# Projection matmuls spread over the transpose groups with later drains, and the first chunk's state loads moved to another DMA queue

A Trainium2 kernel in raw Bass, reviewed for correctness before it was run.

## The reference

~~~python
import numpy as np
import jax
import jax.numpy as jnp
def _softmax(x, axis=-1):
    return jax.nn.softmax(x, axis=axis)
def _gelu(x):
    return jax.nn.gelu(x, approximate=True)
def _silu(x):
    return jax.nn.silu(x)
def _sigmoid(x):
    return jax.nn.sigmoid(x)
def _layernorm(x, axis=-1, eps=1e-05):
    m = jnp.mean(x, axis=axis, keepdims=True)
    v = jnp.var(x, axis=axis, keepdims=True)
    return (x - m) / jnp.sqrt(v + eps)
def _scatter_add(tgt, idx, src, axis=0):
    return tgt.at[idx].add(src)
def _segment_sum(src, seg, n):
    return jax.ops.segment_sum(src, seg, n)
kernel_name = 'mk_macaron_d1_jaxref_r2_dce682'
def setup_inputs(seed: int=0):
    np.random.seed(seed)
    _w = jnp.asarray
    def _L0_attn_setup():
        import jax, jax.numpy as jnp
        import numpy as np
        import math
        D_MODEL = 1024
        D_STATE = 16
        EXPAND = 2
        D_INNER = D_MODEL * EXPAND
        DT_RANK = math.ceil(D_MODEL / 16)
        BATCH, SEQ_LEN = (2, 256)
        key = jax.random.key(seed)
        ks = jax.random.split(key, 6)
        x = jax.random.normal(ks[0], (BATCH, SEQ_LEN, D_INNER), dtype=jnp.float32)
        A_log = jnp.log(jax.random.uniform(ks[1], (D_INNER, D_STATE), minval=0.5, maxval=16.0, dtype=jnp.float32))
        D = jnp.ones((D_INNER,), dtype=jnp.float32)
        x_proj_w = 0.02 * jax.random.normal(ks[2], (DT_RANK + 2 * D_STATE, D_INNER), dtype=jnp.float32)
        dt_init_std = DT_RANK ** (-0.5)
        dt_proj_w = jax.random.uniform(ks[3], (D_INNER, DT_RANK), minval=-dt_init_std, maxval=dt_init_std, dtype=jnp.float32)
        dt = jnp.exp(jax.random.uniform(ks[4], (D_INNER,), dtype=jnp.float32) * (math.log(0.1) - math.log(0.001)) + math.log(0.001))
        dt = jnp.clip(dt, 0.0001, None)
        dt_proj_b = dt + jnp.log(-jnp.expm1(-dt))
        return {'x': x, 'A_log': A_log, 'D': D, 'x_proj_w': x_proj_w, 'dt_proj_w': dt_proj_w, 'dt_proj_b': dt_proj_b}
    _L0_attn_in = _L0_attn_setup()
    def _L0_ffn_setup():
        import jax, jax.numpy as jnp
        import numpy as np
        N_STREAMS = 4
        DIM = 512
        SINKHORN_ITERS = 50
        SINKHORN_TAU = 0.1
        RMS_EPS = 1.1920929e-07
        def sinkhorn_log(logits, num_iters=SINKHORN_ITERS, tau=SINKHORN_TAU):
            Z = logits / tau
            u0 = jnp.zeros(Z.shape[:-1], Z.dtype)
            v0 = jnp.zeros_like(u0)
            def step(carry, _):
                u, v = carry
                u = -jax.nn.logsumexp(Z + v[..., None, :], axis=-1)
                v = -jax.nn.logsumexp(Z + u[..., :, None], axis=-2)
                return ((u, v), None)
            (u, v), _ = jax.lax.scan(step, (u0, v0), None, length=num_iters)
            return jnp.exp(Z + u[..., :, None] + v[..., None, :])
        key = jax.random.key(seed)
        ks = jax.random.split(key, 6)
        B, T = (4, 1024)
        n, C = (N_STREAMS, DIM)
        wd = n * C
        x = jax.random.normal(ks[0], (B, T, wd), dtype=jnp.float32)
        W_res = 0.01 * jax.random.normal(ks[1], (n * n, wd), dtype=jnp.float32)
        W_pre = 0.01 * jax.random.normal(ks[2], (n, wd), dtype=jnp.float32)
        W_post = 0.01 * jax.random.normal(ks[3], (n, wd), dtype=jnp.float32)
        H_res_base = jnp.full((n, n), -0.5, dtype=jnp.float32)
        H_res_base = H_res_base.at[jnp.arange(n), jnp.arange(n)].set(0.0)
        H_pre_base = jnp.zeros((n,), dtype=jnp.float32).at[0].set(1.0)
        H_post_base = jnp.zeros((n,), dtype=jnp.float32)
        gate = jnp.array([5.0], dtype=jnp.float32)
        W_branch = 1.0 / np.sqrt(C) * jax.random.normal(ks[4], (C, C), dtype=jnp.float32)
        return {'x': x, 'W_res': W_res, 'W_pre': W_pre, 'W_post': W_post, 'H_res_base': H_res_base, 'H_pre_base': H_pre_base, 'H_post_base': H_post_base, 'gate': gate, 'W_branch': W_branch}
    _L0_ffn_in = _L0_ffn_setup()
    _d = {'L0_attn_x': _L0_attn_in['x'], 'L0_attn_A_log': _L0_attn_in['A_log'], 'L0_attn_D': _L0_attn_in['D'], 'L0_attn_x_proj_w': _L0_attn_in['x_proj_w'], 'L0_attn_dt_proj_w': _L0_attn_in['dt_proj_w'], 'L0_attn_dt_proj_b': _L0_attn_in['dt_proj_b'], 'L0_ffn_W_res': _L0_ffn_in['W_res'], 'L0_ffn_W_pre': _L0_ffn_in['W_pre'], 'L0_ffn_W_post': _L0_ffn_in['W_post'], 'L0_ffn_H_res_base': _L0_ffn_in['H_res_base'], 'L0_ffn_H_pre_base': _L0_ffn_in['H_pre_base'], 'L0_ffn_H_post_base': _L0_ffn_in['H_post_base'], 'L0_ffn_gate': _L0_ffn_in['gate'], 'L0_ffn_W_branch': _L0_ffn_in['W_branch']}
    _x0 = _d['L0_attn_x']
    _d['L0_attn_x'] = jax.random.normal(jax.random.fold_in(jax.random.key(seed), 1), (2, 2048, 2048), dtype=_x0.dtype)
    del _x0
    return _d
def reference(L0_attn_x, L0_attn_A_log, L0_attn_D, L0_attn_x_proj_w, L0_attn_dt_proj_w, L0_attn_dt_proj_b, L0_ffn_W_res, L0_ffn_W_pre, L0_ffn_W_post, L0_ffn_H_res_base, L0_ffn_H_pre_base, L0_ffn_H_post_base, L0_ffn_gate, L0_ffn_W_branch):
    def _L0_attn_ref(x, A_log, D, x_proj_w, dt_proj_w, dt_proj_b):
        import jax, jax.numpy as jnp
        import numpy as np
        import math
        D_MODEL = 1024
        D_STATE = 16
        EXPAND = 2
        D_INNER = D_MODEL * EXPAND
        DT_RANK = math.ceil(D_MODEL / 16)
        BATCH, SEQ_LEN = (2, 256)
        A = -jnp.exp(A_log)
        xp = jnp.einsum('bld,rd->blr', x, x_proj_w)
        dt_in = xp[..., :DT_RANK]
        B = xp[..., DT_RANK:DT_RANK + D_STATE]
        C = xp[..., DT_RANK + D_STATE:]
        dt = jax.nn.softplus(jnp.einsum('blr,dr->bld', dt_in, dt_proj_w) + dt_proj_b)
        dA = jnp.exp(dt[..., None] * A)
        dBx = dt[..., None] * B[:, :, None, :] * x[..., None]
        def step(h, inp):
            dA_t, dBx_t, C_t = inp
            h = dA_t * h + dBx_t
            y = jnp.einsum('bdn,bn->bd', h, C_t)
            return (h, y)
        h0 = jnp.zeros((x.shape[0], D_INNER, D_STATE), dtype=x.dtype)
        _, ys = jax.lax.scan(step, h0, (jnp.moveaxis(dA, 1, 0), jnp.moveaxis(dBx, 1, 0), jnp.moveaxis(C, 1, 0)))
        y = jnp.moveaxis(ys, 0, 1) + D * x
        return y
    def _L0_ffn_ref(x, W_res, W_pre, W_post, H_res_base, H_pre_base, H_post_base, gate, W_branch):
        import jax, jax.numpy as jnp
        import numpy as np
        N_STREAMS = 4
        DIM = 512
        SINKHORN_ITERS = 50
        SINKHORN_TAU = 0.1
        RMS_EPS = 1.1920929e-07
        def sinkhorn_log(logits, num_iters=SINKHORN_ITERS, tau=SINKHORN_TAU):
            Z = logits / tau
            u0 = jnp.zeros(Z.shape[:-1], Z.dtype)
            v0 = jnp.zeros_like(u0)
            def step(carry, _):
                u, v = carry
                u = -jax.nn.logsumexp(Z + v[..., None, :], axis=-1)
                v = -jax.nn.logsumexp(Z + u[..., :, None], axis=-2)
                return ((u, v), None)
            (u, v), _ = jax.lax.scan(step, (u0, v0), None, length=num_iters)
            return jnp.exp(Z + u[..., :, None] + v[..., None, :])
        B, T, nC = x.shape
        n = N_STREAMS
        C = nC // n
        x_norm = x * jax.lax.rsqrt(jnp.mean(x * x, axis=-1, keepdims=True) + RMS_EPS)
        H_res_logits = (x_norm @ W_res.T).reshape(B, T, n, n) + H_res_base
        H_pre_logits = x_norm @ W_pre.T + H_pre_base
        H_post_logits = x_norm @ W_post.T + H_post_base
        H_res = sinkhorn_log(H_res_logits)
        H_pre = jax.nn.softmax(H_pre_logits, axis=-1)
        H_post = jax.nn.softmax(H_post_logits, axis=-1)
        g = jax.nn.sigmoid(gate)[0]
        I = jnp.eye(n, dtype=H_res.dtype)
        H_res = (1.0 - g) * I + g * H_res
        x_streams = x.reshape(B, T, n, C)
        x_pre = jnp.einsum('btnc,btn->btc', x_streams, H_pre)
        y = x_pre @ W_branch
        x_mixed = jnp.einsum('btij,btjc->btic', H_res, x_streams)
        y_distributed = jnp.einsum('btc,btn->btnc', y, H_post)
        return (x_mixed + y_distributed).reshape(B, T, nC)
    x = L0_attn_x
    x = x + 0.5 * _L0_ffn_ref(_layernorm(x, axis=-1), L0_ffn_W_res, L0_ffn_W_pre, L0_ffn_W_post, L0_ffn_H_res_base, L0_ffn_H_pre_base, L0_ffn_H_post_base, L0_ffn_gate, L0_ffn_W_branch)
    x = x + _L0_attn_ref(_layernorm(x, axis=-1), L0_attn_A_log, L0_attn_D, L0_attn_x_proj_w, L0_attn_dt_proj_w, L0_attn_dt_proj_b)
    x = x + 0.5 * _L0_ffn_ref(_layernorm(x, axis=-1), L0_ffn_W_res, L0_ffn_W_pre, L0_ffn_W_post, L0_ffn_H_res_base, L0_ffn_H_pre_base, L0_ffn_H_post_base, L0_ffn_gate, L0_ffn_W_branch)
    return x
_drawn_inputs = setup_inputs
def setup_inputs(seed=0):
    import zlib
    import numpy as np
    out = dict(_drawn_inputs(seed))
    spreads = {'L0_attn_D': (1.0, 0.2), 'L0_ffn_H_post_base': (0.0, 0.8)}
    factors = {}
    for name, (base, spread) in spreads.items():
        noise = np.random.default_rng([zlib.crc32(name.encode()), seed]).standard_normal(out[name].shape)
        drawn = base * np.exp(spread * noise) if base else spread * noise
        out[name] = jnp.asarray(drawn.astype(out[name].dtype))
    for name, factor in factors.items():
        out[name] = (out[name] * factor).astype(out[name].dtype)
    return out
~~~

## The kernel before

This version passed the check below.

Parts that the change does not touch are left out, as marked.

~~~python
from contextlib import ExitStack
import concourse.bass as bass
from concourse import mybir
F32 = mybir.dt.float32
ALU = mybir.AluOpType
ACT = mybir.ActivationFunctionType
AX = mybir.AxisListType
P = 128
BATCH, SEQ, D = 2, 2048, 2048
TOKENS = BATCH * SEQ
STREAMS = 4
W = D // STREAMS
KB = W // P
DT = D // P
TPR = P // STREAMS
Q = 4
GT = Q * TPR
G = 8
R = G * Q
BLOCKS = TOKENS // (G * GT)
GH = 2 * G
HALVES = TOKENS // (GH * GT)
RING = 4
S = 16
RANK = 64
NP = RANK + 2 * S
NL = 24
T = 512
CHUNKS = TOKENS // T
CPB = SEQ // T
LN_EPS = 1e-5
RMS_EPS = 1.1920929e-07
TAU_INV = 10.0
ITERS_PER_ABSORB = 7
ABSORBS = 7
ASKS = 6 + 2 * ABSORBS
ABSORB_STEPS = 12 * ITERS_PER_ABSORB - 3
STEPS = 22 + ABSORB_STEPS * ABSORBS
EXP_AND_LN = "natural_log_exp_and_others"
ONE, TWO = 1, 2
C_IDENT = 0
C_HALF = C_IDENT + P
C_SEL = C_HALF + 8
C_STREAM = C_SEL + Q * P
C_TOKEN = C_STREAM + STREAMS
C_COLS = C_TOKEN + TPR
class Memory:
    def __init__(self, nc, ctx, tag):
        self.nc, self.ctx, self.tag = nc, ctx, tag
    def sb(self, name, shape):
        return self.ctx.enter_context(self.nc.sbuf_tensor(f"{self.tag}_{name}", shape, F32))
    def ps(self, name, shape):
        return self.ctx.enter_context(self.nc.psum_tensor(f"{self.tag}_{name}", shape, F32))
def signals(nc, ctx, tag, names, pairs=("stored",)):
    s = {n: ctx.enter_context(nc.semaphore(f"{tag}_{n}")) for n in names}
    for n in pairs:
        s[n] = [ctx.enter_context(nc.semaphore(f"{tag}_{n}{h}")) for h in range(2)]
# ... lines 58 to 75 left out
CALLS = BLOCKS + 1
def row_statistics(nc, e, m, s, rows, b, rms, half=None):
    V = nc.vector
    call = half if half is not None else b + 1
    begin, end = (0, G) if half is None else (half * G // 2, (half + 1) * G // 2)
    with e.Fori(begin // 2, end // 2, 1) as gg:
        for h in range(2):
            e.wait_ge(s["loaded"][h], 16 + (b * (G // 2) + gg + 1) * 16)
            for q in range(Q):
                r = (gg * 2 + h) * Q + q
                V.bn_stats(m.bn[:, bass.ds(r, 1), :], rows[:, bass.ds((b % 2) * R + r, 1), :]).then_inc(s["bn"], 1)
    e.wait_ge(s["bn"], b * R + end * Q)
    c = Chain(e, s["stat"], call * (28 if rms else 20))
# ... lines 89 to 106 left out
    V.tensor_scalar(m.ve[:, :], m.var8[:, :], 1.0 / D, LN_EPS, ALU.mult, ALU.add).then_inc(s["ve"], 1)
    e.wait_ge(s["pow"], (call * 2 if rms else call) + 1)
    if rms:
        c.then(V.tensor_scalar(m.var8[:, :], m.var8[:, :], 1.0 / D, None, ALU.mult))
# ... lines 111 to 133 left out
def load_groups(sp, s, rows, src):
# ... lines 135 to 143 left out
    with sp.Fori(G, BLOCKS * G // 2, 1) as i:
        for h in range(2):
            sp.wait_ge(s["tp_full"], (i * 2 + h - 2 * G + 1) * KB)
            load(i * 2 + h, h)
def rows_of(x, n):
# ... lines 149 to 167 left out
def pool_roots(nc, e, m, s, call, rms):
    e.wait_ge(s["ve"], (call * 2 if rms else call) + 1)
    nc.gpsimd.tensor_tensor(m.pow1[:, :], m.ve[:, :], m.minus_half, ALU.pow).then_inc(s["pow"], 1)
    if rms:
        e.wait_ge(s["ve"], call * 2 + 2)
        nc.gpsimd.tensor_tensor(m.pow2[:, :], m.msq[:, :], m.minus_half, ALU.pow).then_inc(s["pow"], 1)
def wait_for_row(e, s, n, early):
    e.wait_ge(s["row"], 1 if early else n // G + 2)
def ffn_program(nc, tag, s, src, dst, consts, w_logit, base, gate, w_branch):
    with ExitStack() as ctx:
        m = Memory(nc, ctx, tag)
        V, A, PE, POOL = nc.vector, nc.scalar, nc.tensor, nc.gpsimd
# ... lines 180 to 219 left out
        def _(sp):
            sp.dma_start(const[:, :], consts).then_inc(s["const"], 16)
            sp.dma_start(wl[:, :, :], w_logit).then_inc(s["weights"], 16)
            sp.dma_start(wb[:, :, :], w_branch).then_inc(s["weights"], 16)
            sp.dma_start(base_b[:, :], base.partition_broadcast(P)).then_inc(s["weights"], 16)
            sp.dma_start(gate_b[:, :], gate.partition_broadcast(P)).then_inc(s["weights"], 16)
            load_groups(sp, s, xh, src)
            def load_again(n, h):
# ... lines 228 to 242 left out
        def _(pool):
# ... lines 244 to 246 left out
            def build_pre(n, h, half):
                pool.wait_ge(s["coef"], half + 1)
                pool.wait_ge(s["xp_full"], n + 1)
                POOL.tensor_tensor(
                    pre_blk[:, h, :, :], bcast(token_mask.unsqueeze(1), [P, Q, TPR]),
                    bcast(m5[:, :, bass.ds(n, 1), 4], [P, Q, TPR]), ALU.mult).then_inc(s["pre_blk"], 1)
            def build_mix(n, h):
                pool.wait_ge(s["blk_free"], n + 1)
# ... lines 255 to 259 left out
                POOL.tensor_tensor(
                    post_blk[:, h, :, :], bcast(ident.unsqueeze(2), [P, P, 4]),
                    bcast(h_post[:, bass.ds(n, 1), :], [P, P, 4]), ALU.mult).then_inc(s["post_blk"], 1)
            build_pre(0, 0, 0)
            for half in range(HALVES):
# ... lines 265 to 275 left out
        def _(pe):
# ... lines 277 to 281 left out
            def logits(half):
                for g in range(GH + 1):
                    n = half * GH + g
                    if g < GH:
                        pe.wait_ge(s["norm"], n * Q + Q)
                        for k in range(KB):
                            pe.wait_ge(s["xT_in"], n * KB + k + 1)
                            for q in range(Q):
                                mm = PE.transpose(tp[k][:, q * P:(q + 1) * P],
                                                  xh[:, g * Q + q, k * P:(k + 1) * P], ident)
                            mm.then_inc(s["tp_full"], 1)
                    if g >= 1:
                        pe.wait_ge(s["xT_in"], KB + n * KB)
                        pe.wait_ge(s["lg_in"], n)
                        for d in range(DT):
                            mm = PE.matmul(lp[:, :], xT[:, (g - 1) % 2, d, :], wl[:, d, :],
                                           start=(d == 0), stop=(d == DT - 1))
                        mm.then_inc(s["logits"], 1)
            def coefficients_to_rows(half):
                pe.wait_ge(s["h5"], half + 1)
# ... lines 302 to 305 left out
            def mix(half):
                def pre_mix(n):
# ... lines 308 to 312 left out
                    for k in range(KB):
                        for q in range(Q):
                            mm = PE.matmul(xp[:, k * GT + q * TPR:k * GT + (q + 1) * TPR],
                                           rows[:, r + q, k * P:(k + 1) * P], pre_blk[:, n % 2, q, :],
                                           start=True, stop=True)
                    mm.then_inc(s["xp_full"], 1)
                def branch(n):
                    pe.wait_ge(s["xpT_in"], ONE + n + 1)
                    pe.wait_ge(s["y_in"], n + 1)
                    for k in range(KB):
                        mm = PE.matmul(yp[:, :], xpT[:, k * GT:(k + 1) * GT], wb[:, k, :],
                                       start=(k == 0), stop=(k == KB - 1))
                    mm.then_inc(s["y_full"], 1)
                def mix_rows(n, q):
                    rows, r = slot_rows(n)
# ... lines 328 to 355 left out
        def _(act):
# ... lines 357 to 367 left out
            def transposed(n, h):
                act.wait_ge(s["logits"], n + 1)
                for k in range(KB):
                    act.wait_ge(s["tp_full"], n * KB + k + 1)
                    A.activation(xT[:, h, k::KB, :],
                                 tp[k][:, :].rearrange("p (n j) -> p j n", j=STREAMS),
                                 ACT.Copy).then_inc(s["xT_in"], 1)
            def logits_in(n):
                act.wait_ge(s["logits"], TWO + n + 1)
                A.activation(lg[:, bass.ds(n, 1), :], lp[:, :].unsqueeze(1), ACT.Copy).then_inc(s["lg_in"], 1)
            def normalise_group(n, early=False):
                wait_for_row(act, s, n, early)
                for q in range(Q):
                    normalise(nc, m, xh[:, bass.ds((n % GH) * Q + q, 1), :], n * Q + q).then_inc(s["norm"], 1)
            def pair(n, first=False, begin=False, end=False):
                early = begin and first and n == 0
                if begin:
# ... lines 385 to 418 left out
            def mixed(n, h, half, last=False, ahead=True):
# ... lines 420 to 422 left out
                for q in range(Q):
# ... lines 424 to 426 left out
                    A.activation(rows[:, bass.ds(r + q, 1), :], op[q % 2][:, :].unsqueeze(1), ACT.Identity,
                                 bias=m.row[:, 0, bass.ds(n * Q + q, 1)]).then_inc(s["o_out"], 1)
                    if q < 2 and half == 0 and ahead:
                        normalise_again(n + 2, h, 2 * q)
# ... lines 431 to 433 left out
                act.wait_ge(s["stored"][h], (n // 2 + 1) * 16)
                act.dma_start(rows_of(dst, n), rows[:, bass.ds(r, Q), :]).then_inc(s["stored"][h], 16)
            for b in range(BLOCKS // 2):
                pair(b * G, first=(b == 0), begin=True)
# ... lines 438 to 475 left out
        def _(dve):
# ... lines 477 to 485 left out
            g4, g4_part = [P, GH, 4, 4], [P, GH // 2, 4, 4]
            def part(h):
                return slice(h * GH // 2, (h + 1) * GH // 2)
            def by_row(t):
# ... lines 490 to 494 left out
            def weights_of(half):
# ... lines 496 to 525 left out
                def absorb(a):
                    dve.wait_ge(s["given"], half * ASKS + 6 + a * 2)
                    ca = Chain(dve, s["sink"], half * STEPS + first + a * ABSORB_STEPS)
                    for i in range(ITERS_PER_ABSORB):
                        if i:
                            ca.both(lambda h: V.tensor_tensor(
                                by_row(tmp)[:, part(h)], by_row(pr)[:, part(h)],
                                bcast(uv[:, 1, part(h), :].unsqueeze(2), g4_part), ALU.mult))
                        ca.both(lambda h: V.tensor_reduce(sm[:, part(h), :], by_row(tmp if i else pr)[:, part(h)],
                                                          AX.X, ALU.add))
                        ca.both(lambda h: V.reciprocal(uv[:, 0, part(h), :], sm[:, part(h), :]))
                        ca.both(lambda h: V.tensor_tensor(
                            by_row(tmp)[:, part(h)], by_row(pr)[:, part(h)],
                            bcast(uv[:, 0, part(h), :].unsqueeze(3), g4_part), ALU.mult))
                        ca.both(lambda h: V.tensor_reduce(sm[:, part(h), :], by_col(tmp)[:, part(h)],
                                                          AX.X, ALU.add))
                        if i < ITERS_PER_ABSORB - 1:
                            ca.both(lambda h: V.reciprocal(uv[:, 1, part(h), :], sm[:, part(h), :]))
                    ca.wait()
                    V.reciprocal(uv[:, 1, :, :], sm[:, :, :]).then_inc(s["ask"], 1)
                    dve.wait_ge(s["given"], half * ASKS + 6 + a * 2 + 1)
                    ca.then(V.tensor_tensor(by_row(z), by_row(z), over(luv[:, 0, :, :]), ALU.add))
                    V.tensor_tensor(by_row(z), by_row(z), bcast(luv[:, 1, :, :].unsqueeze(2), g4),
                                    ALU.add).then_inc(s["ask"], 1)
                    assert ca.steps == ABSORB_STEPS, ca.steps
                if half == 0:
# ... lines 552 to 554 left out
                    with dve.Fori(2, ABSORBS, 1) as a:
                        absorb(a)
                else:
                    with dve.Fori(0, ABSORBS, 1) as a:
                        absorb(a)
# ... lines 560 to 565 left out
                for q in range(Q):
                    dve.wait_ge(s["rp_full"], half * Q + q + 1)
                    c.then(V.tensor_tensor(rep[:, :, :], rp[:, :].rearrange("p (n j) -> p n j", j=4),
                                           bcast(stream_mask.unsqueeze(1), [P, GH * 5, 4]), ALU.mult))
                    dve.sem_inc(s["rp_free"], 1)
                    c.then(V.tensor_reduce(m5[:, q, groups, :].rearrange("p g i -> p (g i)"),
# ... lines 572 to 575 left out
                c.then(V.tensor_tensor(mh, mh, bcast(
                    ms.rearrange("p (g q) -> p q g", q=Q).unsqueeze(3), [P, Q, GH, 5]), ALU.mult))
                c.then(V.scalar_tensor_tensor(dsc[:, :], ms, i_half[:, 0:1], std, ALU.mult, ALU.add))
                c.then(V.tensor_tensor(dm[:, :, :, :],
                                       bcast(dsc[:, :].rearrange("p (g q) -> p q g", q=Q).unsqueeze(3), [P, Q, GH, 4]),
                                       bcast(stream_mask.unsqueeze(1).unsqueeze(1), [P, Q, GH, 4]), ALU.mult))
                mx = m5[:, :, groups, 0:4]
                V.tensor_tensor(mx, mx, dm[:, :, :, :], ALU.add).then_inc(s["coef"], 1)
                assert asked == 5 and c.steps == STEPS, (asked, c.steps)
            first_block_statistics(nc, dve, m, s, xh, True)
            with dve.Fori(1, BLOCKS - 1, 1) as b:
                row_statistics(nc, dve, m, s, xh, b, True)
            for half in range(HALVES):
                weights_of(half)
FFN_SIGNALS = ["const", "weights", "coef", "blk_free", "pre_blk", "mix_blk", "post_blk", "norm", "norm_again",
               "tp_full", "xT_in", "logits", "lg_in", "h5", "rp_free", "rp_full", "xp_full", "xpT_in",
               "y_full", "y_in", "o_full", "o_out", "gate", "ask", "given", "setup", "sink",
               "zeroed", "bn", "stat", "ve", "pow", "row"]
def project_program(nc, tag, s, src, normed, projected, consts, w_proj):
    with ExitStack() as ctx:
        m = Memory(nc, ctx, tag)
        V, A, PE = nc.vector, nc.scalar, nc.tensor
        const = m.sb("const", [P, C_SEL])
        ident = const[:, C_IDENT:C_IDENT + P]
        m.minus_half = const[:, C_HALF:C_HALF + 8]
        statistics_buffers(m)
        xh = m.sb("xh", [P, 2 * R, W])
        wp = m.sb("wp", [P, DT, NP])
        CG = T // GT
        xT = m.sb("xT", [P, DT, 2, T])
        proj = m.sb("proj", [NP, T])
        tp = [m.ps(f"tp{i}", [P, W]) for i in range(4)]
        pp = [m.ps(f"pp{i}", [NP, T]) for i in range(2)]
        block = ctx.enter_context(nc.Block())
        FOUR = len(tp)
        @block.sync
        def _(sp):
            sp.dma_start(const[:, :], consts[:, 0:C_SEL]).then_inc(s["const"], 16)
            sp.dma_start(wp[:, :, :], w_proj).then_inc(s["weights"], 16)
            load_groups(sp, s, xh, src)
        @block.gpsimd
        def _(pool):
            pool.wait_ge(s["const"], 16)
            with pool.Fori(0, CALLS, 1) as call:
                pool_roots(nc, pool, m, s, call, False)
        @block.vector
        def _(dve):
            dve.wait_ge(s["const"], 16)
            first_block_statistics(nc, dve, m, s, xh, False)
            with dve.Fori(1, BLOCKS, 1) as b:
                row_statistics(nc, dve, m, s, xh, b, False)
        @block.tensor
        def _(pe):
            pe.wait_ge(s["const"], 16)
            pe.wait_ge(s["weights"], 16)
            def project_chunk(c):
                pe.wait_ge(s["xT_in"], FOUR + (c + 1) * CG * KB)
                pe.wait_ge(s["proj_in"], c + 1)
                for d in range(DT):
                    mm = PE.matmul(pp[c % 2][:, :], wp[:, d, :], xT[:, d, c % 2, :],
                                   start=(d == 0), stop=(d == DT - 1))
                mm.then_inc(s["proj_full"], 1)
            for b in range(BLOCKS):
                for g in range(G):
                    n = b * G + g
                    pe.wait_ge(s["norm"], n * Q + Q)
                    for k in range(KB):
                        pe.wait_ge(s["xT_in"], n * KB + k + 1)
                        for q in range(Q):
                            mm = PE.transpose(tp[k][:, q * P:(q + 1) * P],
                                              xh[:, (b % 2) * R + g * Q + q, k * P:(k + 1) * P], ident)
                        mm.then_inc(s["tp_full"], 1)
                    if g % CG == 0 and n:
                        project_chunk(n // CG - 1)
            project_chunk(CHUNKS - 1)
        @block.scalar
        def _(act):
            act.sem_inc(s["xT_in"], FOUR)
            act.sem_inc(s["proj_in"], TWO)
            act.sem_inc(s["stored"][0], 16)
            act.sem_inc(s["stored"][1], 16)
            act.sem_inc(s["sent"], 16)
            def normalise_group(n, early=False):
                wait_for_row(act, s, n, early)
                for q in range(Q):
                    normalise(nc, m, xh[:, bass.ds((n % (2 * G)) * Q + q, 1), :],
                              n * Q + q).then_inc(s["norm"], 1)
            def projected_chunk(c, h):
                act.wait_ge(s["proj_full"], c + 1)
                act.wait_ge(s["sent"], (c + 1) * 16)
                A.activation(proj[:, :], pp[h][:, :], ACT.Copy).then_inc(s["proj_in"], 1)
                act.wait_ge(s["proj_in"], TWO + c + 1)
                act.dma_start(projected[:, bass.ts(c, T)], proj[:, :]).then_inc(s["sent"], 16)
            def block_of_chunks(b, first=False):
                normalise_group(b * G, first)
                normalise_group(b * G + 1, first)
                for h in range(2):
                    c = b * 2 + h
                    for g in range(CG):
                        n = c * CG + g
                        if h * CG + g + 2 < G:
                            normalise_group(n + 2, first and n + 2 < G // 2)
                        for k in range(KB):
                            act.wait_ge(s["tp_full"], n * KB + k + 1)
                            if g == 0 and k == 0:
                                act.wait_ge(s["stored"][h], (b + 1) * 16)
                                act.wait_ge(s["proj_in"], c + 1)
                            A.activation(xT[:, k::KB, h, g * GT:(g + 1) * GT],
                                         tp[k][:, :].rearrange("p (n j) -> p j n", j=STREAMS),
                                         ACT.Copy).then_inc(s["xT_in"], 1)
                        if g == 2 and not (first and h == 0):
                            projected_chunk(c - 1, 1 - h)
                    act.wait_ge(s["xT_in"], FOUR + (c + 1) * CG * KB)
                    act.dma_start(normed[bass.ts(c, DT * P), :].rearrange("(d p) t -> p d t", p=P),
                                  xT[:, :, h, :]).then_inc(s["stored"][h], 16)
            block_of_chunks(0, first=True)
            with act.Fori(1, BLOCKS, 1) as b:
                block_of_chunks(b)
            projected_chunk(CHUNKS - 1, 1)
            for h in range(2):
                act.wait_ge(s["stored"][h], 16 + 16 * BLOCKS)
            act.wait_ge(s["sent"], 16 + 16 * CHUNKS)
PROJECT_SIGNALS = ["const", "weights", "norm", "tp_full", "xT_in", "proj_full", "proj_in", "sent",
                   "zeroed", "bn", "stat", "ve", "pow", "row"]
C_CHAN = S + 2
PE_STATES = (5, 10, 15)
DVE_STATES = tuple(n for n in range(S) if n not in PE_STATES)
NPE, NDVE = len(PE_STATES), len(DVE_STATES)
HSLOTS = 8
GSLOTS = 4
ASLOTS = 3
SCAN_CREDIT = 4
PIECE = 2 * S // (DT // 2)
B_LOADS = 16 * (S // PIECE)
C_LOADS = 16 * (1 + S // PIECE)
K = CHUNKS * DT
def scan_program(nc, tag, s, x_in, normed, projected, x_out, consts, channels, w_dt, keep):
    with ExitStack() as ctx:
        m = Memory(nc, ctx, tag)
        V, A, PE, POOL = nc.vector, nc.scalar, nc.tensor, nc.gpsimd
        ident = m.sb("ident", [P, P])
        keep_sb = m.sb("keep", [P, K])
        bc = m.sb("bc", [P, 2, 2 * S, T])
        dt_in = m.sb("dt_in", [RANK, 2, T])
        xn = m.sb("xn", [P, 2, T])
        x_blk = m.sb("x_blk", [P, 2, T // P, P])
        chan = m.sb("chan", [P, 2, C_CHAN])
        wdt = m.sb("wdt", [RANK, 2, P])
        neg_a = m.sb("neg_a", [P, 2, S])
        rl, ln1p = (m.sb(n, [P, T]) for n in ("rl", "ln1p"))
        neg_dt = m.sb("neg_dt", [P, 2, T])
        diag_d = m.sb("diag_d", [P, 2, P])
        h_last = m.sb("h_last", [P, DT, S])
        h_first = m.sb("h_first", [P, 2, S])
        bx = m.sb("bx", [P, ASLOTS, T])
        hs = m.sb("hs", [P, HSLOTS, T])
        ch = m.sb("ch", [P, GSLOTS, T])
        y_sb = m.sb("y_sb", [P, T])
        o_sb = m.sb("o_sb", [P, 2, T // P, P])
        decay_sb = m.sb("decay_sb", [P, T])
        u_sb = m.sb("u_sb", [P, T])
        u_time = m.sb("u_time", [P, T // P, P])
        b_diag = m.sb("b_diag", [P, 2, NPE, T // P, P])
        decay = [m.ps(f"decay{i}", [P, T]) for i in range(ASLOTS)]
        u = m.ps("u", [P, T])
        acc = [m.ps(f"acc{i}", [P, T]) for i in range(2)]
        bx_pe = m.ps("bx_pe", [P, T])
        dt_raw = turned = turned_u = m.ps("work", [P, T])
        block = ctx.enter_context(nc.Block())
        x_tok = x_in.rearrange("(n j) c -> n (j c)", j=STREAMS)
        out_tok = x_out.rearrange("(n j) c -> n (j c)", j=STREAMS)
        def token_block(x, k):
            return x[bass.ds((k // DT) * T, T), bass.ds((k % DT) * P, P)].rearrange("(a p) c -> p a c", p=P)
        def ring_slot(n):
            return DVE_STATES.index(n) % ASLOTS
        def slot_used(k, n):
            i = DVE_STATES.index(n)
            last = DVE_STATES[i - ASLOTS] if i >= ASLOTS else max(
                v for v in DVE_STATES if ring_slot(v) == i) - S
            return SCAN_CREDIT + k * S + last + 1
        def pe_used(k, n):
            j = PE_STATES.index(n)
            return SCAN_CREDIT + k * S + (PE_STATES[j - 1] if j else PE_STATES[-1] - S) + 1
        @block.sync
        def _(sp):
            def load(k, h):
                sp.wait_ge(s["diag"], k + 1)
                sp.dma_start(chan[:, h, :], channels[bass.ts(k % DT, P), :]).then_inc(s["params"][h], 16)
                sp.dma_start(wdt[:, h, :], w_dt[bass.ts(k % DT, RANK), :]).then_inc(s["params"][h], 16)
                sp.wait_ge(s["skip"], k + 1)
                sp.dma_start(xn[:, h, :], normed[bass.ts(k, P), :]).then_inc(s["xn"][h], 16)
                sp.wait_ge(s["turned"], k + 1)
                sp.dma_start(x_blk[:, h, :, :], token_block(x_tok, k)).then_inc(s["x_blk"][h], 16)
            def load_dt_in(c):
                sp.dma_start(dt_in[:, bass.ds(c % 2, 1), :],
                             projected[0:RANK, bass.ts(c, T)].unsqueeze(1)).then_inc(s["chunk"], 16)
            def load_states(c, i, signal):
                sp.dma_start(bc[:, bass.ds(c % 2, 1), bass.ds(i * PIECE, PIECE), :],
                             projected[bass.ds(RANK + i * PIECE, PIECE), bass.ts(c, T)]
                             .unsqueeze(0).unsqueeze(0).partition_broadcast(P)).then_inc(signal, 16)
            sp.dma_start(ident[:, :], consts[:, C_IDENT:C_IDENT + P]).then_inc(s["const"], 16)
            sp.dma_start(keep_sb[:, :], keep).then_inc(s["const"], 16)
            load_dt_in(0)
            for i in range(DT // 2):
                load_states(0, i, s["b"] if i < DT // 4 else s["chunk"])
            with sp.Fori(0, CHUNKS - 1, 1) as c:
                for h in range(2):
                    load(c * DT + h, h)
                sp.wait_ge(s["b"], (c + 1) * B_LOADS)
                sp.wait_ge(s["chunk"], c * C_LOADS + C_LOADS)
                sp.wait_ge(s["scaled"], HSLOTS + c * DT * S)
                load_dt_in(c + 1)
                load_states(c + 1, 0, s["b"])
                for first, signal in ((1, s["b"]), (DT // 4, s["chunk"])):
                    with sp.Fori(first, DT // 4 * (1 if first == 1 else 2), 1) as i:
                        for h in range(2):
                            load(c * DT + i * 2 + h, h)
                        load_states(c + 1, i, signal)
            with sp.Fori(0, DT // 2, 1) as i:
                for h in range(2):
                    load((CHUNKS - 1) * DT + i * 2 + h, h)
        @block.scalar
        def _(act):
            act.preload_act_table_set(EXP_AND_LN)
            act.sem_inc(s["diag"], TWO)
            act.sem_inc(s["y_in"], ONE)
            act.sem_inc(s["u_in"], ONE)
            act.sem_inc(s["stored"][0], 16)
            act.sem_inc(s["stored"][1], 16)
            def softplus_abs(k, h):
                act.wait_ge(s["params"][h], (k // 2) * 32 + 32)
                A.activation(neg_a[:, h, :], chan[:, h, 0:S], ACT.Exp).then_inc(s["neg_a"], 1)
                act.wait_ge(s["dt_raw"], k + 1)
                act.wait_ge(s["neg_dt"], k + 1)
                A.activation(ln1p[:, :], dt_raw[:, :], ACT.Abs, bias=chan[:, h, S + 1:S + 2]).then_inc(s["soft"], 1)
            def softplus_relu(k, h):
                A.activation(rl[:, :], dt_raw[:, :], ACT.Relu, bias=chan[:, h, S + 1:S + 2]).then_inc(s["dt_read"], 1)
            def softplus_exp(k):
                act.wait_ge(s["soft"], k * 3 + 1)
                A.activation(ln1p[:, :], ln1p[:, :], ACT.Exp, scale=-1.0).then_inc(s["soft"], 1)
            def softplus_log(k):
                act.wait_ge(s["soft"], k * 3 + 2)
                A.activation(ln1p[:, :], ln1p[:, :], ACT.Ln, bias=1.0).then_inc(s["soft"], 1)
            def make_diag(k, h):
                act.wait_ge(s["skip"], k + 1)
                A.activation(diag_d[:, h, :], ident[:, :], ACT.Copy, scale=chan[:, h, S:S + 1]).then_inc(s["diag"], 1)
            def make_first(k, h, saved):
                act.wait_ge(s["state"], saved)
                A.activation(h_first[:, h, :], h_last[:, bass.ds(k % DT, 1), :].rearrange("p a n -> p (a n)"),
                             ACT.Copy, scale=keep_sb[:, bass.ds(k, 1)]).then_inc(s["first"], 1)
            def copy_u(k):
                act.wait_ge(s["u"], k + 1)
                act.wait_ge(s["u_turned"], k + 1)
                A.activation(u_sb[:, :], u[:, :], ACT.Copy).then_inc(s["u_in"], 1)
            def copy_turned_u(k):
                act.wait_ge(s["u_turned"], ONE + k + 1)
                act.wait_ge(s["bx_pe"], ONE + k * NPE)
                A.activation(u_time[:, :, :].rearrange("p a c -> p (a c)"), turned_u[:, :],
                             ACT.Copy).then_inc(s["u_time"], 1)
            def step(k, h, first=False, last=False):
                act.wait_ge(s["neg_a"], k + 1)
                act.wait_ge(s["neg_dt"], ONE + k + 1)
                for n in range(S):
                    if n in PE_STATES:
                        act.wait_ge(s["scan"], pe_used(k, n))
                        out = decay_sb
                    else:
                        act.wait_ge(s["scan"], slot_used(k, n))
                        out = decay[ring_slot(n)]
                    A.activation(out[:, :], neg_dt[:, h, :], ACT.Exp,
                                 scale=neg_a[:, h, n:n + 1]).then_inc(s["decay"], 1)
                    if n == 3:
                        copy_turned_u(k)
                    if n == 6 and not first:
                        copy_sum(k - 1, 1 - h)
                    if n == 8 and not last:
                        softplus_abs(k + 1, 1 - h)
                    if n == 9 and not last:
                        softplus_relu(k + 1, 1 - h)
                    if n == 10 and not last:
                        softplus_exp(k + 1)
                    if n == 11 and not last:
                        softplus_log(k + 1)
                    if n == 12 and not last:
                        make_diag(k + 1, 1 - h)
                    if n == 13 and not first:
                        copy_turned(k - 1, 1 - h)
                    if n == 14 and not last:
                        make_first(k + 1, 1 - h, k * 2 + 1)
                    if n == S - 1 and not last:
                        copy_u(k + 1)
            def copy_sum(k, h):
# ... lines 868 to 884 left out
            copy_u(0)
            step(0, 0, first=True)
            with act.Fori(0, (K - 2) // 2, 1) as i:
                step(i * 2 + 1, 1)
# ... lines 889 to 895 left out
        def _(dve):
# ... lines 897 to 911 left out
            def step(k, h, first=False, last=False):
# ... lines 913 to 917 left out
                def scan(n):
                    U = k * S + n
                    if n == 0:
                        dve.wait_ge(s["first"], k + 1)
                        dve.wait_ge(s["state"], k * 2 + 1)
                    if n == HSLOTS:
# ... lines 924 to 934 left out
                def save(k, half):
                    dve.wait_ge(s["scan"], SCAN_CREDIT + k * S + (half + 1) * HSLOTS)
                    V.tensor_scalar(h_last[:, bass.ds(k % DT, 1), half * HSLOTS:(half + 1) * HSLOTS],
                                    hs[:, :, T - 1].unsqueeze(1), 1.0, None, ALU.mult).then_inc(s["state"], 1)
                dve.wait_ge(s["b"], (k // DT + 1) * B_LOADS)
                dve.wait_ge(s["u_in"], ONE + k + 1)
# ... lines 941 to 963 left out
        def _(pool):
            pool.sem_inc(s["scaled"], HSLOTS)
            pool.wait_ge(s["const"], 32)
            def make_b_diag(c):
                k = c * DT
                pool.wait_ge(s["b"], (c + 1) * B_LOADS)
                for j, n in enumerate(PE_STATES):
                    POOL.tensor_tensor(
                        b_diag[:, bass.ds((k // DT) % 2, 1), j, :, :].rearrange("p o a t -> p (o a) t"),
                        bc[:, bass.ds((k // DT) % 2, 1), n, :].rearrange("p o (a t) -> p (o a) t", t=P),
                        bcast(ident[:, :].unsqueeze(1), [P, T // P, P]), ALU.mult).then_inc(s["b_diag"], 1)
            def products(c, begin, end):
                with pool.Fori(begin // 2, end // 2, 1) as i:
                    for h in range(2):
                        k = c * DT + i * 2 + h
                        for n in range(S):
                            U = k * S + n
                            if h == 0 and n == 0:
                                pool.wait_ge(s["chunk"], (c + 1) * C_LOADS)
                            pool.wait_ge(s["summed"], U + 1)
                            pool.wait_ge(s["scan"], SCAN_CREDIT + U + 1)
# ... lines 985 to 995 left out
        def _(pe):
# ... lines 997 to 1002 left out
            def raw_dt(k, h):
                pe.wait_ge(s["params"][h], (k // 2) * 32 + 32)
                pe.wait_ge(s["chunk"], (k // DT + 1) * C_LOADS)
                PE.matmul(dt_raw[:, :], wdt[:, h, :], dt_in[:, bass.ds((k // DT) % 2, 1), :]
                          .rearrange("p a t -> p (a t)"), start=True, stop=True).then_inc(s["dt_raw"], 1)
            def turn_u(k):
                pe.wait_ge(s["u_in"], ONE + k + 1)
                for a in range(T // P):
                    mm = PE.transpose(turned_u[:, a * P:(a + 1) * P], u_sb[:, a * P:(a + 1) * P], ident[:, :])
                mm.then_inc(s["u_turned"], 1)
            def make_input(k, n):
                pe.wait_ge(s["b_diag"], (k // DT + 1) * NPE)
                pe.wait_ge(s["u_time"], k + 1)
                pe.wait_ge(s["scan"], pe_used(k, n))
                for a in range(T // P):
                    mm = PE.matmul(bx_pe[:, a * P:(a + 1) * P], u_time[:, a, :],
                                   b_diag[:, bass.ds((k // DT) % 2, 1), PE_STATES.index(n), a, :]
                                   .rearrange("p o t -> p (o t)"), start=True, stop=True)
                mm.then_inc(s["bx_pe"], 1)
            def turn(k, h):
                pe.wait_ge(s["y_in"], ONE + k + 1)
# ... lines 1024 to 1026 left out
                for a in range(T // P):
                    mm = PE.matmul(turned[:, a * P:(a + 1) * P], y_sb[:, a * P:(a + 1) * P], ident[:, :],
                                   start=False, stop=(a == T // P - 1))
                mm.then_inc(s["turned"], 1)
            def step(k, h, first=False, last=False):
                pe.wait_ge(s["diag"], TWO + k + 1)
                pe.wait_ge(s["u"], k + 1)
# ... lines 1034 to 1038 left out
                for n in range(S):
                    pe.wait_ge(s["scaled"], HSLOTS + k * S + n + 1)
                    mm = PE.matmul(acc[h][:, :], ident[:, :], ch[:, n % GSLOTS, :],
                                   start=False, stop=(n == S - 1))
                    mm.then_inc(s["summed"], 1)
                    if n + 5 in PE_STATES:
                        make_input(k, n + 5)
# ... lines 1046 to 1070 left out
SCAN_SIGNALS = ["const", "chunk", "b", "b_diag", "u_in", "u_turned", "u_time", "bx_pe", "turned", "dt_read", "y_in", "turned_in", "neg_a", "dt_raw", "soft",
                "neg_dt", "scan", "decay", "state", "first", "skip", "diag", "bx", "u", "scaled", "summed"]
def build(nc, x, w_logit, base, gate, w_branch, w_proj, channels, w_dt, consts, keep, out):
    def scratch(name, shape):
        return nc.dram_tensor(name, shape, F32, kind="Internal").ap()
# ... lines 1076 to 1099 left out
def kernel(L0_attn_x, L0_attn_A_log, L0_attn_D, L0_attn_x_proj_w, L0_attn_dt_proj_w, L0_attn_dt_proj_b,
# ... lines 1101 to 1123 left out
    aps = {n: nc.dram_tensor(f"{n}_dram", a.shape, F32, kind="ExternalInput").ap() for n, a in arrays.items()}
    out = nc.dram_tensor("out_dram", [TOKENS * STREAMS, W], F32, kind="ExternalOutput").ap()
# ... lines 1126 to 1129 left out
~~~

## The change

In the projection pass, each chunk's sixteen accumulating matmuls are cut into four parts. One part follows each group's transposes, so the tensor engine no longer stops transposing for a whole chunk. The scalar engine drains a chunk's projection two chunks later, just before it refills the same `xT` slot, so one wait serves both purposes. In the scan pass, the first chunk's B and C row loads are issued from the scalar queue, so the sync engine reaches the first parameter loads sooner.

~~~diff
--- before.py
+++ after.py
@@ -627,15 +627,17 @@
         @block.tensor
         def _(pe):
             pe.wait_ge(s["const"], 16)
             pe.wait_ge(s["weights"], 16)
-            def project_chunk(c):
-                pe.wait_ge(s["xT_in"], FOUR + (c + 1) * CG * KB)
-                pe.wait_ge(s["proj_in"], c + 1)
-                for d in range(DT):
+            def project_part(c, part):
+                if part == 0:
+                    pe.wait_ge(s["xT_in"], FOUR + (c + 1) * CG * KB)
+                    pe.wait_ge(s["proj_in"], c + 1)
+                for d in range(part * DT // CG, (part + 1) * DT // CG):
                     mm = PE.matmul(pp[c % 2][:, :], wp[:, d, :], xT[:, d, c % 2, :],
                                    start=(d == 0), stop=(d == DT - 1))
-                mm.then_inc(s["proj_full"], 1)
+                if part == CG - 1:
+                    mm.then_inc(s["proj_full"], 1)
             for b in range(BLOCKS):
                 for g in range(G):
                     n = b * G + g
                     pe.wait_ge(s["norm"], n * Q + Q)
@@ -644,11 +646,12 @@
                         for q in range(Q):
                             mm = PE.transpose(tp[k][:, q * P:(q + 1) * P],
                                               xh[:, (b % 2) * R + g * Q + q, k * P:(k + 1) * P], ident)
                         mm.then_inc(s["tp_full"], 1)
-                    if g % CG == 0 and n:
-                        project_chunk(n // CG - 1)
-            project_chunk(CHUNKS - 1)
+                    if n >= CG:
+                        project_part(n // CG - 1, g % CG)
+            for part in range(CG):
+                project_part(CHUNKS - 1, part)
         @block.scalar
         def _(act):
             act.sem_inc(s["xT_in"], FOUR)
             act.sem_inc(s["proj_in"], TWO)
@@ -677,21 +680,21 @@
                             normalise_group(n + 2, first and n + 2 < G // 2)
                         for k in range(KB):
                             act.wait_ge(s["tp_full"], n * KB + k + 1)
                             if g == 0 and k == 0:
+                                if not first:
+                                    projected_chunk(c - 2, h)
                                 act.wait_ge(s["stored"][h], (b + 1) * 16)
-                                act.wait_ge(s["proj_in"], c + 1)
                             A.activation(xT[:, k::KB, h, g * GT:(g + 1) * GT],
                                          tp[k][:, :].rearrange("p (n j) -> p j n", j=STREAMS),
                                          ACT.Copy).then_inc(s["xT_in"], 1)
-                        if g == 2 and not (first and h == 0):
-                            projected_chunk(c - 1, 1 - h)
                     act.wait_ge(s["xT_in"], FOUR + (c + 1) * CG * KB)
                     act.dma_start(normed[bass.ts(c, DT * P), :].rearrange("(d p) t -> p d t", p=P),
                                   xT[:, :, h, :]).then_inc(s["stored"][h], 16)
             block_of_chunks(0, first=True)
             with act.Fori(1, BLOCKS, 1) as b:
                 block_of_chunks(b)
+            projected_chunk(CHUNKS - 2, 0)
             projected_chunk(CHUNKS - 1, 1)
             for h in range(2):
                 act.wait_ge(s["stored"][h], 16 + 16 * BLOCKS)
             act.wait_ge(s["sent"], 16 + 16 * CHUNKS)
@@ -755,8 +758,12 @@
             return SCAN_CREDIT + k * S + last + 1
         def pe_used(k, n):
             j = PE_STATES.index(n)
             return SCAN_CREDIT + k * S + (PE_STATES[j - 1] if j else PE_STATES[-1] - S) + 1
+        def load_states(e, c, i, signal):
+            e.dma_start(bc[:, bass.ds(c % 2, 1), bass.ds(i * PIECE, PIECE), :],
+                         projected[bass.ds(RANK + i * PIECE, PIECE), bass.ts(c, T)]
+                         .unsqueeze(0).unsqueeze(0).partition_broadcast(P)).then_inc(signal, 16)
         @block.sync
         def _(sp):
             def load(k, h):
                 sp.wait_ge(s["diag"], k + 1)
@@ -768,30 +775,24 @@
                 sp.dma_start(x_blk[:, h, :, :], token_block(x_tok, k)).then_inc(s["x_blk"][h], 16)
             def load_dt_in(c):
                 sp.dma_start(dt_in[:, bass.ds(c % 2, 1), :],
                              projected[0:RANK, bass.ts(c, T)].unsqueeze(1)).then_inc(s["chunk"], 16)
-            def load_states(c, i, signal):
-                sp.dma_start(bc[:, bass.ds(c % 2, 1), bass.ds(i * PIECE, PIECE), :],
-                             projected[bass.ds(RANK + i * PIECE, PIECE), bass.ts(c, T)]
-                             .unsqueeze(0).unsqueeze(0).partition_broadcast(P)).then_inc(signal, 16)
             sp.dma_start(ident[:, :], consts[:, C_IDENT:C_IDENT + P]).then_inc(s["const"], 16)
             sp.dma_start(keep_sb[:, :], keep).then_inc(s["const"], 16)
             load_dt_in(0)
-            for i in range(DT // 2):
-                load_states(0, i, s["b"] if i < DT // 4 else s["chunk"])
             with sp.Fori(0, CHUNKS - 1, 1) as c:
                 for h in range(2):
                     load(c * DT + h, h)
                 sp.wait_ge(s["b"], (c + 1) * B_LOADS)
                 sp.wait_ge(s["chunk"], c * C_LOADS + C_LOADS)
                 sp.wait_ge(s["scaled"], HSLOTS + c * DT * S)
                 load_dt_in(c + 1)
-                load_states(c + 1, 0, s["b"])
+                load_states(sp, c + 1, 0, s["b"])
                 for first, signal in ((1, s["b"]), (DT // 4, s["chunk"])):
                     with sp.Fori(first, DT // 4 * (1 if first == 1 else 2), 1) as i:
                         for h in range(2):
                             load(c * DT + i * 2 + h, h)
-                        load_states(c + 1, i, signal)
+                        load_states(sp, c + 1, i, signal)
             with sp.Fori(0, DT // 2, 1) as i:
                 for h in range(2):
                     load((CHUNKS - 1) * DT + i * 2 + h, h)
         @block.scalar
@@ -801,8 +802,10 @@
             act.sem_inc(s["y_in"], ONE)
             act.sem_inc(s["u_in"], ONE)
             act.sem_inc(s["stored"][0], 16)
             act.sem_inc(s["stored"][1], 16)
+            for i in range(DT // 2):
+                load_states(act, 0, i, s["b"] if i < DT // 4 else s["chunk"])
             def softplus_abs(k, h):
                 act.wait_ge(s["params"][h], (k // 2) * 32 + 32)
                 A.activation(neg_a[:, h, :], chan[:, h, 0:S], ACT.Exp).then_inc(s["neg_a"], 1)
                 act.wait_ge(s["dt_raw"], k + 1)
~~~

## The check

The check is the build for the chip, then a run in the instruction-level simulator with its race detector on. The run must end, and the outputs must be finite and agree with the reference within bounds. The ways it can end:

A. it passes
B. a data race: two accesses to the same memory (SBUF, PSUM or DRAM) that nothing orders, a PSUM bank conflict among them
C. a semaphore race: a wait that different increments can meet, or an increment or clear that is not ordered with a wait and can change what the wait sees
D. deadlock or hang: instructions wait on each other for ever, whether the build finds the cycle, the simulator stops, or the run times out
E. NaN or inf turns up in an output or on the way
F. wrong values: finite, but they differ from the reference by more than the check allows
G. a read of memory that was never written or still holds another tile's data, or an access out of bounds
H. the build refuses the kernel: no space, an operand or instruction that the hardware rules do not allow, or a check of the builder such as low-precision accumulation
I. the chip stops the program with an error

## The review, before the run

The constants are KB=4, DT=16, CG=4, G=8, BLOCKS=4, CHUNKS=8, so n runs over 0..31.

**Coverage of the parts.** `if n >= CG: project_part(n // CG - 1, g % CG)` gives chunks 0..6 at n=4..31. Since G is a multiple of CG, `g % CG` equals n % 4. The tail loop does chunk 7. Part p covers d=4p..4p+3. `start` falls only on d=0 and `stop` only on d=15, and `proj_full` rises once per chunk, to 8 in all. The sum order is unchanged.

**Open accumulation group.** The group in `pp[c % 2]` now stays open across transposes into `tp[k]`. Each `tp` and `pp` tensor is 512 fp32 wide, which is one whole bank, six banks in all. The Trainium skill's page on PSUM says a start flag clears written-bits only within its own bank and quadrants. A transpose therefore cannot disturb the partial sum.

**`xT` slot reuse (least trusted in the projection).** The scalar engine's `act.wait_ge(s["proj_in"], c + 1)` is gone. For chunk c ≥ 2 it now runs `projected_chunk(c - 2, h)` before the first write to slot h. That waits for `proj_full` ≥ c-1, which means the last matmul of chunk c-2 has completed. That chunk was the last reader of this slot on the tensor engine. The `normed` store that read the slot is still covered by `stored[h]` ≥ (b+1)*16. Chunks 0 and 1 write fresh slots. While chunk c-1 is being multiplied from slot 1-h, the scalar engine writes only slot h.

**`pp` reuse.** `project_part(c, 0)` waits for `proj_in` ≥ c+1. With two credits this means c-1 drains, namely chunks 0..c-2, so the bank is free. The drain at chunk c reads `pp[h]` while the tensor engine fills the other bank with chunk c-1.

**Deadlock trace.**
- At n=8 the scalar engine waits for `tp_full` ≥ 33 and then `proj_full` ≥ 1. The tensor engine queued part 3 of chunk 0 at n=7, ahead of those transposes.
- At n=12 the tensor engine wants `xT_in` ≥ 52 and `proj_in` ≥ 3. The scalar engine drained chunk 0 at n=8, before evacuating groups 8..11.
- In general, chunk c's first part at n=4c+4 needs the drain of chunk c-2. That drain happens at n=4c and depends on matmuls queued by n=4c-1 and, through `tp_full`, on the transposes of n=4c, all ahead of that part.
- At the tail, chunk 7 needs `proj_in` ≥ 8, which is six drains. Chunk 5 drains at the start of chunk 7, so this is met.

**Drain count.** The loop over b=1..3 drains chunks 0..5. The two trailing calls drain 6 in `pp[0]` and 7 in `pp[1]`. `sent` ends at 16+128, matching the final wait. `proj` itself is guarded by `sent` before each rewrite. The smallest dynamic index is 2*1-2=0, so no slice goes negative.

**Scan loads.** PIECE=4, so there are eight loads. Four go to `b` (64 = B_LOADS). Four go to `chunk`, which with the sync engine's `load_dt_in(0)` makes 80 = C_LOADS. `chunk` now receives unordered increments from two queues, and this is the place in the whole change that deserves the least trust. Every visible wait on it is for a multiple of 80, so all five DMAs must land. No wait takes a partial count. The sync engine issues chunk 1's increments only after `sp.wait_ge(s["b"], ...)` and `sp.wait_ge(s["chunk"], ...)` pass, so a later DMA cannot stand in for an earlier one. That wait also orders the later overwrite of `bc` slot 0 after the scalar queue's first load.

**Hazards at the start of the scan.** The scalar engine waits for all `projected` and `normed` stores at the end of the projection block, so the DRAM reads are ordered. Reuse of SBUF for `bc` relies on the block boundary, as the sync queue's loads did before. The eight DMAs need no wait on the scalar engine, and the two `diag` credits are given before them. The scalar queue already issues DMAs, and the access pattern is the same.

**Build.** `load_states` is now defined at program scope, and every shown caller passes the engine. No shape or dtype changes.

Chances: A 90%, B 3%, C 3%, D 2%, E 0.3%, F 0.7%, G 0.4%, H 0.5%, I 0.1%.

Forecast: A.

## The result

The version passed the check.

## Why

The version passed. No earlier try and no run with a part left out is shown, so what follows is read from the code.

**One signal per chunk.** Sixteen matmuls still make one sum. `start=(d == 0)` falls in part 0 and `stop=(d == DT - 1)` in part 3. `if part == CG - 1:` lets `proj_full` rise once per chunk. Had every part signalled, the count would run four times too fast. The drains inside the loop also follow a wait on `tp_full` for transposes queued behind the drained chunk's last part, but the two trailing drains do not. The wait of chunk 6's drain for 7 would have been met long before, and the scalar engine could read `pp[0]` while part 3 of chunk 6 was still adding to it.

**The `xT` slot.** The old line `act.wait_ge(s["proj_in"], c + 1)` asked that chunk c-2 be drained before slot h was refilled. `projected_chunk(c - 2, h)` now stands before the first refill of slot h, and its `act.wait_ge(s["proj_full"], c + 1)` with c-2 put in asks for c-1. That count comes from the last matmul that reads the slot. The store to `normed` is still covered by `stored[h]`. The wait on `tp_full` just before the drain points the same way: the transposes of group 4c are queued behind part 3 of chunk c-2, which stands at n=4c-1. The wait on `proj_full` names the slot's last matmul directly.

**Why two chunks back.** Before group 8 is evacuated, `xT_in` can reach 4 + 32 = 36. Chunk 0 finishes with part 3 at n=7, before the transposes of n=8, so the scalar engine's wait for `proj_full` of 1 can be met.

Suppose the drain named chunk 1 at that point. In code order the scalar engine would stop before group 8's first activation. The tensor engine's part 3 of chunk 1 stands at n=11, behind the transposes of n=9, whose first wait on `xT_in` is for 37. Each would then wait for the other: a deadlock.

**The two banks of `pp`.** Part 0 of chunk c waits for `proj_in` of c+1, which with two credits means c-1 drains. Chunk 2 starts at n=12 and needs one drain, which the scalar engine made at group 8. Drain and matmuls use different banks, `pp[h]` against `pp[1 - h]`. The transposes between the parts write `tp[k]`, which are other banks, so their flags cannot clear the open sum's bits.

**Ends of the loop.** `if not first:` keeps chunks 0 and 1 from draining chunks -2 and -1. Blocks 1 to 3 drain chunks 0 to 5, and two calls drain 6 and 7. With `projected_chunk(CHUNKS - 2, 0)` missing, `sent` would stop at 16 + 96 = 112, and `projected_chunk(CHUNKS - 1, 1)` would hang in its own wait for 128.

**Scan loads.** Signal `b` gets four loads, 64 in all. Signal `chunk` gets four from the scalar queue and one from sync, 80 in all. The Trainium skill's page "DMA: Bandwidth & Descriptors" warns that when DMAs in flight share a semaphore, a later one's early completions can fill an earlier one's count. Here the waits in view ask for whole chunks. Sync issues the next chunk's loads to these signals only after `sp.wait_ge(s["b"], (c + 1) * B_LOADS)` and the matching wait on `chunk`. A wait on part of the 80, say 16 for `dt_in` alone, could be met by increments from the scalar queue's loads.

**What is not settled.** The run does not show which single wait is needed, nor whether the change is faster. The ordering at the block boundary between the programs is not in view; the old sync-queue loads relied on it too.

## On a chip

A simulator pass leaves open how fast the change is and how the DMAs from two queues overlap on a chip; no chip run is shown. By the code, the waits in view on `b` and `chunk` are for full counts, so the landing order within a chunk should not matter. The Trainium skill's page "PSUM — Partial Sum Buffer" calls a same bank and quadrant access by two engines at once an error, and the code keeps the drain and the running matmuls in different `pp` banks.

## The review in hindsight

The forecast was right. A central step was replacing the deleted `proj_in` wait with an actual order: `projected_chunk(c - 2, h)` waits on `proj_full`, and the last matmul of chunk c-2 is the slot's last reader on the tensor engine. Its deadlock trace noted, for n=8, that the `tp_full` wait just before is for transposes queued behind that same matmul. The review then tested the cross-wait with numbers (33 and 1 at n=8, 52 and 3 at n=12) and counted the drains through to `sent` at 16+128, which closes the tail.

On the scan side it counted both queues into `chunk` and saw that sync issues the next chunk's increments only after the full counts. It limited that claim to the visible waits, as the printed code requires.

It did not work out the neighbouring choice, a drain one chunk back at the same place, which would deadlock; doing so shows that a drain at this position cannot name a later chunk. That is an addition, not an error in its reasoning.

## What to carry to other kernels

When a long accumulation is cut into parts between other work, check that start and stop each happen once, that the count the reader waits for is reached only with the last matmul, and that what runs in between writes other banks or quadrants. When a wait is deleted because another call now stands in its place, name the last reader and the increment it makes, then trace the first reuse and the tail with numbers. When DMAs on one semaphore move to a second queue, check that every wait asks for the full count and that no later increment can be issued before that count is reached.
